# A change to a kernel

A Trainium2 kernel in Tile for eight cores. Each change is traced through the code before it is run; then its result is given, and at the end why.

## The reference

~~~python
import numpy as np
import jax
import jax.numpy as jnp
def _softmax(x, axis=-1):
    return jax.nn.softmax(x, axis=axis)
def _gelu(x):
    return jax.nn.gelu(x, approximate=True)
def _silu(x):
    return jax.nn.silu(x)
def _sigmoid(x):
    return jax.nn.sigmoid(x)
def _layernorm(x, axis=-1, eps=1e-05):
    m = jnp.mean(x, axis=axis, keepdims=True)
    v = jnp.var(x, axis=axis, keepdims=True)
    return (x - m) / jnp.sqrt(v + eps)
def _scatter_add(tgt, idx, src, axis=0):
    return tgt.at[idx].add(src)
def _segment_sum(src, seg, n):
    return jax.ops.segment_sum(src, seg, n)
kernel_name = 'mk_flamingo_gated_d1_seqx_r4_1cbab5'
def setup_float32(seed: int=0):
    np.random.seed(seed)
    _w = jnp.asarray
    def _rec_inputs():
        import jax
        import jax.numpy as jnp
        _rk = jax.random.key(0)
        x = -0.0002928 + 1 * jax.random.normal(jax.random.fold_in(_rk, 1), (2, 1024, 256), jnp.float32)
        _lenS = 1024 - jax.random.randint(jax.random.fold_in(_rk, 7), (2,), 0, max(1, 1024 // 4) + 1, jnp.int32)
        _lenS2 = 64 - jax.random.randint(jax.random.fold_in(_rk, 8), (2,), 0, max(1, 64 // 4) + 1, jnp.int32)
        _ctx_1024P = jax.random.normal(jax.random.fold_in(_rk, 11), (2, 16, 256), jnp.float32)
        _ctx_1024c = jax.random.dirichlet(jax.random.fold_in(_rk, 511), 0.3 * jnp.ones((16,), jnp.float32), (2, 64))
        _ctx_1024t = jnp.einsum('bsk,bkd->bsd', _ctx_1024c, _ctx_1024P)
        _ctx_1024t = _ctx_1024t * jax.lax.rsqrt(jnp.mean(jnp.square(_ctx_1024t)) + 1e-12) * 0.953939
        ctx_1024 = -1.39393e-06 + 0.999914 * (_ctx_1024t + 0.3 * jax.random.normal(jax.random.fold_in(_rk, 611), (2, 64, 256), jnp.float32))
        _g = jax.random.normal(jax.random.fold_in(_rk, 9001), (2, 1), jnp.float32)
        _g = jnp.sign(_g) * jnp.maximum(jnp.abs(_g), 1.0) + (_g == 0) * 1.0
        g_xattn = _g[0]
        g_ffn = _g[1]
        return (x, ctx_1024, g_xattn, g_ffn)
    x, ctx_1024, g_xattn, g_ffn = _rec_inputs()
    def _L0_xattn_setup():
        import jax, jax.numpy as jnp
        import numpy as np
        B, N, D_MODEL, H, DH = (2, 512, 256, 16, 64)
        SCALE = DH ** (-0.5)
        key = jax.random.key(0)
        ks = jax.random.split(key, 6)
        def lin(k, fan_in, shape):
            return jax.random.normal(k, shape, dtype=jnp.float32) / np.sqrt(fan_in)
        return {'x': jax.random.normal(ks[0], (B, N, D_MODEL), dtype=jnp.float32), 'context': jax.random.normal(ks[1], (B, N, D_MODEL), dtype=jnp.float32), 'Wq': lin(ks[2], D_MODEL, (D_MODEL, H * DH)), 'Wk': lin(ks[3], D_MODEL, (D_MODEL, H * DH)), 'Wv': lin(ks[4], D_MODEL, (D_MODEL, H * DH)), 'Wo': lin(ks[5], H * DH, (H * DH, D_MODEL)), 'bo': jnp.zeros((D_MODEL,), dtype=jnp.float32)}
    _L0_xattn_all = _L0_xattn_setup()
    _L0_xattn_in = {k: v for k, v in _L0_xattn_all.items() if k in ('Wq', 'Wk', 'Wv', 'Wo', 'bo')}
    del _L0_xattn_all
    def _L0_ffn_setup():
        import jax, jax.numpy as jnp
        import numpy as np
        B, T, H = (8, 512, 256)
        F = 1024
        E = 8
        TOP_K = 2
        key = jax.random.key(0)
        ks = jax.random.split(key, 6)
        s_h = 1.0 / np.sqrt(H)
        s_f = 1.0 / np.sqrt(F)
        return {'hidden_states': jax.random.normal(ks[0], (B, T, H), dtype=jnp.float32), 'gate_w': jax.random.uniform(ks[1], (H, E), minval=-s_h, maxval=s_h, dtype=jnp.float32), 'w1': jax.random.uniform(ks[2], (E, H, F), minval=-s_h, maxval=s_h, dtype=jnp.float32), 'b1': jax.random.uniform(ks[3], (E, F), minval=-s_h, maxval=s_h, dtype=jnp.float32), 'w2': jax.random.uniform(ks[4], (E, F, H), minval=-s_f, maxval=s_f, dtype=jnp.float32), 'b2': jax.random.uniform(ks[5], (E, H), minval=-s_f, maxval=s_f, dtype=jnp.float32)}
    _L0_ffn_all = _L0_ffn_setup()
    _L0_ffn_in = {k: v for k, v in _L0_ffn_all.items() if k in ('gate_w', 'w1', 'b1', 'w2', 'b2')}
    del _L0_ffn_all
    return {'x': x, 'ctx_1024': ctx_1024, 'g_xattn': g_xattn, 'g_ffn': g_ffn, 'L0_xattn_Wq': _L0_xattn_in['Wq'], 'L0_xattn_Wk': _L0_xattn_in['Wk'], 'L0_xattn_Wv': _L0_xattn_in['Wv'], 'L0_xattn_Wo': _L0_xattn_in['Wo'], 'L0_xattn_bo': _L0_xattn_in['bo'], 'L0_ffn_gate_w': _L0_ffn_in['gate_w'], 'L0_ffn_w1': _L0_ffn_in['w1'], 'L0_ffn_b1': _L0_ffn_in['b1'], 'L0_ffn_w2': _L0_ffn_in['w2'], 'L0_ffn_b2': _L0_ffn_in['b2']}
def reference_float32(x, ctx_1024, g_xattn, g_ffn, L0_xattn_Wq, L0_xattn_Wk, L0_xattn_Wv, L0_xattn_Wo, L0_xattn_bo, L0_ffn_gate_w, L0_ffn_w1, L0_ffn_b1, L0_ffn_w2, L0_ffn_b2):
    import jax
    import jax.numpy as jnp
    def _L0_xattn_ref(x, context, Wq, Wk, Wv, Wo, bo):
        import jax, jax.numpy as jnp
        import numpy as np
        B, N, D_MODEL, H, DH = (2, 512, 256, 16, 64)
        SCALE = DH ** (-0.5)
        b, n, _ = x.shape
        m = context.shape[1]
        q = (x @ Wq).reshape(b, n, H, DH)
        k = (context @ Wk * SCALE).reshape(b, m, H, DH)
        v = (context @ Wv).reshape(b, m, H, DH)
        scores = jnp.einsum('bihd,bjhd->bhij', q, k)
        attn = jax.nn.softmax(scores, axis=-1)
        out = jnp.einsum('bhij,bjhd->bihd', attn, v)
        out = out.reshape(b, n, H * DH)
        return out @ Wo + bo
    def _L0_ffn_ref(hidden_states, gate_w, w1, b1, w2, b2):
        import jax, jax.numpy as jnp
        import numpy as np
        B, T, H = (8, 512, 256)
        F = 1024
        E = 8
        TOP_K = 2
        b, t, h = hidden_states.shape
        seq_rep = hidden_states.mean(axis=1)
        router_logits = seq_rep @ gate_w
        probs = jax.nn.softmax(router_logits.astype(jnp.float32), axis=-1)
        top_w, top_i = jax.lax.top_k(probs, TOP_K)
        top_w = top_w / top_w.sum(axis=-1, keepdims=True)
        top_w = top_w.astype(hidden_states.dtype)
        combine = jnp.zeros((b, E), dtype=hidden_states.dtype)
        combine = combine.at[jnp.arange(b)[:, None], top_i].set(top_w)
        out = jnp.zeros_like(hidden_states)
        for e in range(E):
            hmid = jax.nn.gelu(jnp.einsum('bth,hf->btf', hidden_states, w1[e]) + b1[e], approximate=False)
            y = jnp.einsum('btf,fh->bth', hmid, w2[e]) + b2[e]
            out = out + combine[:, e][:, None, None] * y
        return out
    x = x + jnp.tanh(g_xattn[0]) * _L0_xattn_ref(_layernorm(x, axis=-1), ctx_1024, L0_xattn_Wq, L0_xattn_Wk, L0_xattn_Wv, L0_xattn_Wo, L0_xattn_bo)
    x = x + jnp.tanh(g_ffn[0]) * _L0_ffn_ref(_layernorm(x, axis=-1), L0_ffn_gate_w, L0_ffn_w1, L0_ffn_b1, L0_ffn_w2, L0_ffn_b2)
    return x
_drawn_inputs = setup_float32
def setup_float32(seed=0):
    import zlib
    import numpy as np
    out = dict(_drawn_inputs(seed))
    spreads = {'L0_xattn_bo': (0.0, 0.1)}
    factors = {'L0_ffn_b1': 7.112, 'L0_ffn_b2': 5.272}
    for name, (base, spread) in spreads.items():
        noise = np.random.default_rng([zlib.crc32(name.encode()), seed]).standard_normal(out[name].shape)
        drawn = base * np.exp(spread * noise) if base else spread * noise
        out[name] = jnp.asarray(drawn.astype(out[name].dtype))
    for name, factor in factors.items():
        out[name] = (out[name] * factor).astype(out[name].dtype)
    return out
def setup_inputs():
    return {k: jnp.asarray(v).astype(jnp.bfloat16) for k, v in setup_float32(0).items()}
def reference(**inputs):
    out = reference_float32(**{k: v.astype(jnp.float32) for k, v in inputs.items()})
    return jax.tree.map(lambda v: v.astype(jnp.bfloat16), out)
~~~

## The kernel

This version passes the check below.

~~~python
from contextlib import ExitStack
from concourse import mybir
import concourse.bass as bass
from concourse.libnrt import CoreAddress, get_dma_mask_from_physical, logical_to_physical_core_id
from concourse.masks import make_identity
BF = mybir.dt.bfloat16
F32 = mybir.dt.float32
U32 = mybir.dt.uint32
AF = mybir.ActivationFunctionType
ALU = mybir.AluOpType
AX = mybir.AxisListType
WF = 640
def input_shard_spec():
    return {"x": ("core_a", ("core_b", "hbm"), None), "ctx_1024": ("core_a", None, None)}
def nth_engine(mask, n):
    return [1 << i for i in range(16) if mask >> i & 1][n]
def kernel(tc, ins, outs):
    nc = tc.nc
    V, S, P, T = nc.vector, nc.scalar, nc.gpsimd, nc.tensor
    with (
        tc.sbuf_pool(name="sb", bufs=1) as sb,
        tc.psum_pool(name="ps", bufs=5) as ps,
        tc.psum_pool(name="po", bufs=1) as po,
        nc.allow_low_precision(reason="bf16 probabilities and residual"),
        tc.manual_schedule(),
        ExitStack() as stack,
    ):
        n_ps = [0]
        def bank(dt=F32):
            n_ps[0] += 1
            return ps.tile([128, 512 if dt == F32 else 1024], dt, tag="bank", name=f"bank{n_ps[0]}")
        def tile(shape, dt, name):
            return sb.tile(shape, dt, name=name)
        xt = tile([128, 2, 256], BF, "xt")
        ctx = tile([64, 256], BF, "ctx")
        wq = tile([128, 2, 1024], BF, "wq")
        wk = tile([128, 2, 1024], BF, "wk")
        wv = tile([128, 2, 1024], BF, "wv")
        wo = tile([128, 8, 256], BF, "wo")
        qsrc = ins["L0_xattn_Wq"].rearrange("(c p) f -> p c f", p=128)
        S.preload_act_table_set("natural_log_exp_and_others")
        nc.sync.dma_start(out=xt[:], in_=ins["x"].rearrange("o (t p) d -> p (o t) d", p=128))
        gx = tile([128, 2], BF, "gx")
        ksrc = ins["L0_xattn_Wk"].rearrange("(c p) f -> p c f", p=128)
        nc.sync.dma_start(out=wk[:, :, 0:512], in_=ksrc[:, :, 0:512])
        nc.sync.dma_start(out=ctx[:], in_=ins["ctx_1024"].rearrange("o k d -> (o k) d"))
        nc.sync.dma_start(out=wk[:, :, 512:1024], in_=ksrc[:, :, 512:1024])
        nc.sync.dma_start(out=wq[:, :, 0:512], in_=qsrc[:, :, 0:512])
        nc.sync.dma_start(out=wq[:, :, 512:1024], in_=qsrc[:, :, 512:1024])
        nc.sync.dma_start(out=gx[:, 0:1], in_=ins["g_xattn"][:].unsqueeze(0).broadcast_to([128, 1]))
        bo = tile([1, 256], BF, "bo")
        nc.sync.dma_start(out=bo[:], in_=ins["L0_xattn_bo"][:].unsqueeze(0))
        nc.sync.dma_start(out=wv[:], in_=ins["L0_xattn_Wv"].rearrange("(c p) f -> p c f", p=128))
        nc.sync.dma_start(out=wo[:], in_=ins["L0_xattn_Wo"].rearrange("(c p) f -> p c f", p=128))
        nc.sync.dma_start(out=gx[:, 1:2], in_=ins["g_ffn"][:].unsqueeze(0).broadcast_to([128, 1]))
        cw1 = tile([128, 2], F32, "cw1")
        gate = tile([128, 2, 8], BF, "gate")
        nc.sync.dma_start(out=gate[:], in_=ins["L0_ffn_gate_w"].rearrange("(c p) e -> p c e", p=128))
        b1r = tile([64, 128], BF, "b1r")
        nc.sync.dma_start(out=b1r[:], in_=ins["L0_ffn_b1"].rearrange("e (j p) -> (e j) p", p=128))
        w1p = tile([128, 8, 2, WF], BF, "w1p")
        for e in range(8):
            nc.sync.dma_start(
                out=w1p[:, e], in_=ins["L0_ffn_w1"][e].rearrange("(c p) f -> p c f", p=128)[:, :, 0:WF]
            )
        warm = tile([128, 512], BF, "warm")
        V.memset(warm[:], 0.0)
        ones = tile([128, 128], BF, "ones")
        V.memset(ones[:], 1.0)
        onesf = tile([128, 128], F32, "onesf")
        V.memset(onesf[:], 1.0)
        eps = tile([128, 1], F32, "eps")
        V.memset(eps[:], 1e-5)
        ind2 = tile([128, 2], BF, "ind2")
        V.memset(ind2[:], 0.0)
        V.memset(ind2[0:64, 0:1], 1.0)
        V.memset(ind2[64:128, 1:2], 1.0)
        onesq = tile([128, 128], BF, "onesq")
        V.memset(onesq[:], 1.0 / 256.0)
        mone = tile([128, 2], F32, "mone")
        V.memset(mone[:], -1.0)
        ident = tile([128, 128], BF, "ident")
        make_identity(nc, ident[:])
        pieces = [(0, slice(0, 256)), (1, slice(0, 160)), (1, slice(160, 256))]
        yall = [tile([128, 7, 256], BF, f"yall{t}") for t in range(2)]
        for piece in yall:
            P.memset(piece[:], 0.0)
        lall = tile([1, 4, 8], F32, "lall")
        cc = stack.enter_context(
            tc.collective(
                replica_groups=[list(range(8))], shared_outs=[lall[:, 0:3, :], *(piece[:] for piece in yall)], sems=1 + len(pieces)
            )
        )
        recv = cc.sems
        def dummies(n, cols=512):
            w = bank()
            for _ in range(n):
                T.matmul(w[:, 0:cols], lhsT=warm[:, 0:128], rhs=warm[:, 0:cols], start=True, stop=True)
        dummies(5)
        st1 = tile([128, 2, 6], F32, "st1")
        mv1 = tile([128, 2, 2], F32, "mv1")
        ln1 = tile([128, 2], F32, "ln1")
        rs1 = tile([128, 2], F32, "rs1")
        xn = tile([128, 2, 256], BF, "xn")
        xnT = tile([128, 2, 256], BF, "xnT")
        g2 = tile([128, 2], F32, "g2")
        tg = tile([128, 2], F32, "tg")
        tgbo = tile([128, 256], BF, "tgbo")
        P.memset(tgbo[:], 0.0)
        P.memset(cw1[:], 0.0)
        def tanh_gate(i):
            c = slice(i, i + 1)
            P.tensor_scalar(g2[:, c], gx[:, c], 2.0, 80.0, op0=ALU.mult, op1=ALU.min)
            S.activation(out=g2[:, c], in_=g2[:, c], func=AF.Exp)
            P.tensor_scalar(g2[:, c], g2[:, c], 1.0, None, op0=ALU.add)
            P.tensor_tensor(tg[:, c], g2[:, c], mone[:, c], op=ALU.pow)
            P.tensor_scalar(tg[:, c], tg[:, c], -2.0, 1.0, op0=ALU.mult, op1=ALU.add)
        ctxT = tile([128, 2, 64], BF, "ctxT")
        outp = [(0, slice(0, 256)), (1, slice(0, 128)), (1, slice(128, 256))]
        obank = [po.tile([128, 512], F32, tag=f"obank{n}", name=f"obank{n}") for n in range(3)]
        ob = [obank[n][:, 0 : cols.stop - cols.start] for n, (_, cols) in enumerate(outp)]
        def residual(ns=range(3)):
            for n in ns:
                t, cols = outp[n]
                T.matmul(ob[n], lhsT=ident[:], rhs=xt[:, t, cols], start=True, stop=False, skip_group_check=True)
        residual(range(2))
        dummies(1, 256)
        cp = bank(BF)
        for c in range(2):
            T.transpose(cp[:, c * 64 : (c + 1) * 64], ctx[:, c * 128 : (c + 1) * 128], ident[0:64, 0:64])
        for t in range(2):
            V.bn_stats(out=st1[:, t, :], in_=xt[:, t, :])
            V.bn_aggr(out=mv1[:, t, :], in_=st1[:, t, :])
            S.activation(out=ln1[:, t : t + 1], in_=mv1[:, t, 1:2], func=AF.Ln, bias=eps[:])
            if t == 1:
                S.copy(ctxT[:].rearrange("p c k -> p (c k)"), cp[:, 0:128])
            S.activation(out=rs1[:, t : t + 1], in_=ln1[:, t : t + 1], func=AF.Exp, scale=-0.5)
        dummies(1)
        for t in range(2):
            V.tensor_scalar(
                xn[:, t, :], xt[:, t, :], mv1[:, t, 0:1], rs1[:, t : t + 1], op0=ALU.subtract, op1=ALU.mult
            )
        def xn_transposed(t):
            tp = bank(BF)
            for c in range(2):
                T.transpose(tp[:, c * 128 : (c + 1) * 128], xn[:, t, c * 128 : (c + 1) * 128], ident[:])
            V.tensor_copy(xnT[:, :, t * 128 : (t + 1) * 128], tp[:, 0:256].rearrange("p (c k) -> p c k", c=2))
        def ctx_proj(w, between=lambda: None):
            b = [bank(), bank()]
            for j in range(8):
                if j == 4:
                    between()
                for c in range(2):
                    T.matmul(
                        b[j // 4][:, j % 4 * 64 : (j % 4 + 1) * 64],
                        lhsT=w[:, c, j * 128 : (j + 1) * 128],
                        rhs=ctxT[:, c, :],
                        start=(c == 0),
                        stop=(c == 1),
                    )
            return [x[:, 0:256] for x in b]
        def flat(ap):
            return ap.rearrange("p j k -> p (j k)")
        kT = tile([128, 8, 64], BF, "kT")
        vT = tile([128, 8, 64], BF, "vT")
        xn_transposed(0)
        kb = ctx_proj(wk, lambda: xn_transposed(1))
        S.mul(flat(kT[:, 0:4, :]), kb[0], 0.125)
        V.tensor_scalar(flat(kT[:, 4:8, :]), kb[1], 0.125, None, op0=ALU.mult)
        tanh_gate(0)
        P.tensor_scalar(tgbo[0:1, :], bo[:], tg[0:1, 0:1], None, op0=ALU.mult)
        qT = tile([128, 8, 256], BF, "qT")
        def q_tokens(g, b, toks):
            for jj in range(2):
                j = 2 * g + jj
                for c in range(2):
                    T.matmul(
                        b[:, jj * 256 + toks.start : jj * 256 + toks.stop],
                        lhsT=wq[:, c, j * 128 : (j + 1) * 128],
                        rhs=xnT[:, c, toks],
                        start=(c == 0),
                        stop=(c == 1),
                        skip_group_check=True,
                    )
        def q_copy(g, b, copy):
            copy(qT[:, 2 * g : 2 * g + 2, :].rearrange("p j k -> p (j k)"), b[:])
        def tok(t):
            return slice(t * 128, (t + 1) * 128)
        def half(h):
            return slice(h * 64, (h + 1) * 64)
        nmx = tile([128, 2, 2, 4, 2], BF, "nmx")
        rcx = tile([128, 2, 2, 2, 2, 2], BF, "rcx")
        et = tile([128, 2, 2, 2, 256], BF, "et")
        pT = tile([128, 2, 2, 2, 256], BF, "pT")
        vwo = tile([128, 2, 2, 2, 256], BF, "vwo")
        sT = {}
        kd = tile([128, 8, 2, 64], BF, "kd")
        def diagonal_keys():
            V.memset(kd[:], 0.0)
            for s in range(2):
                for par in range(2):
                    def of(x):
                        return x[half(par)].rearrange("p (u s i) k -> p u s i k", u=2, s=2)[:, :, s]
                    V.tensor_copy(of(kd[:, :, par ^ s, :]), of(kT))
        def row_max(u, b):
            for t in range(2):
                for jj in range(4):
                    T.matmul(
                        b[t][:, jj * 128 : (jj + 1) * 128],
                        lhsT=qT[:, 4 * u + jj, tok(t)],
                        rhs=kd[:, 4 * u + jj].rearrange("p h k -> p (h k)"),
                        start=True,
                        stop=True,
                    )
                V.tensor_reduce(
                    out=nmx[:, u, t].rearrange("p j h -> p (j h)"),
                    in_=b[t][:].rearrange("p (h k) -> p h k", h=8),
                    axis=AX.X,
                    op=ALU.max,
                    negate=True,
                )
        def all_scores_T(u, b):
            sT[u] = b
            for s in range(2):
                for i in range(2):
                    j = 4 * u + 2 * s + i
                    T.matmul(
                        b[s][:, i * 256 : (i + 1) * 256],
                        lhsT=kd[:, j].rearrange("p h k -> p (h k)"),
                        rhs=qT[:, j, :],
                        start=(i == 0),
                        stop=True,
                        skip_group_check=True,
                    )
        def scores_T(u, b):
            sT[u] = b
            for i in range(2):
                for s in range(2):
                    j = 4 * u + 2 * s + i
                    for par in range(2):
                        T.matmul(
                            b[s][half(par ^ s), i * 256 : (i + 1) * 256],
                            lhsT=kT[half(par), j, :],
                            rhs=qT[half(par), j, :],
                            start=(i == 0),
                            stop=True,
                            skip_group_check=True,
                        )
        wide = tile([128, 2, 2, 2, 2, 64], BF, "wide")
        def widen(columns):
            for s in range(2):
                for pos in range(2):
                    V.tensor_copy(
                        wide[:, s, :, :, pos, :], columns(s, pos).unsqueeze(3).broadcast_to([128, 2, 2, 64])
                    )
        def subtract_max(u):
            b = sT[u]
            widen(lambda s, pos: nmx[:, u, :, 2 * s : 2 * s + 2, pos].rearrange("p t i -> p i t"))
            for s in range(2):
                for i in range(2):
                    for t in range(2):
                        T.matmul(
                            b[s][:, i * 256 + t * 128 : i * 256 + t * 128 + 128],
                            lhsT=wide[:, s, i, t].rearrange("p h k -> p (h k)"),
                            rhs=ident[:],
                            start=False,
                            stop=True,
                            skip_group_check=True,
                        )
        def exps(u):
            b = sT[u]
            for s in range(2):
                S.activation(out=et[:, u, s].rearrange("p i k -> p (i k)"), in_=b[s][:], func=AF.Exp)
        def sums(u, b):
            for s in range(2):
                for t in range(2):
                    for i in range(2):
                        n = (s * 2 + t) * 2 + i
                        T.matmul(
                            b[:, 2 * n : 2 * n + 2], lhsT=et[:, u, s, i, tok(t)], rhs=ind2[:], start=True, stop=True
                        )
            return b
        def reciprocals(u, b):
            V.reciprocal(rcx[:, u].rearrange("p s t i h -> p (s t i h)"), b[:, 0:16])
        def spread(u, b):
            for s in range(2):
                for i in range(2):
                    for t in range(2):
                        n = (s * 2 + i) * 2 + t
                        for h in range(2):
                            for pos in range(2):
                                T.transpose(
                                    b[h][half(pos), n * 64 : (n + 1) * 64],
                                    rcx[half(h), u, s, t, i, pos : pos + 1].broadcast_to([64, 64]),
                                    ident[half(h), half(h)],
                                )
        def all_probs(u, b):
            widen(lambda s, pos: rcx[:, u, s, :, :, pos].rearrange("p t i -> p i t"))
            for s in range(2):
                for i in range(2):
                    for t in range(2):
                        n = (s * 2 + i) * 2 + t
                        T.transpose(
                            b[:, n * 128 : (n + 1) * 128], wide[:, s, i, t].rearrange("p h k -> p (h k)"), ident[:]
                        )
            V.tensor_tensor(
                pT[:, u].rearrange("p s i k -> p (s i k)"), et[:, u].rearrange("p s i k -> p (s i k)"), b[:], op=ALU.mult
            )
        def probs(u, h, b):
            def of(x):
                return x[:, u].rearrange("p s i (t h k) -> p (s i t) h k", t=2, h=2)[:, :, h, :]
            V.tensor_tensor(of(pT), of(et), b[h][:, 0:512].rearrange("p (n k) -> p n k", k=64), op=ALU.mult)
        def vwo_half(u, copies):
            b = [bank(), bank()]
            for i in range(2):
                for s in range(2):
                    j = 4 * u + 2 * s + i
                    for par in range(2):
                        T.matmul(
                            b[s][half(par ^ s), i * 256 : (i + 1) * 256],
                            lhsT=vT[half(par), j, :],
                            rhs=wo[half(par), j, :],
                            start=True,
                            stop=True,
                        )
            for s in range(2):
                if copies[s] is not None:
                    copies[s](vwo[:, u, s].rearrange("p i k -> p (i k)"), b[s][:])
        tc.mark_branch_hint_location("redo", 0)
        qb = [bank() for _ in range(2)]
        for t in range(2):
            for g in range(2):
                q_tokens(g, qb[g], tok(t))
                if t == 1:
                    q_copy(g, qb[g], (V.tensor_copy, S.copy)[g])
        for g in range(2, 4):
            b = bank()
            q_tokens(g, b, slice(0, 256))
            q_copy(g, b, (S.copy, V.tensor_copy)[g - 2])
        scores_T(0, [bank(), bank()])
        exps(0)
        vb = ctx_proj(wv)
        for i in range(2):
            V.tensor_scalar(flat(vT[:, 4 * i : 4 * i + 4, :]), vb[i], tg[:, 0:1], None, op0=ALU.mult)
        scores_T(1, [bank(), bank()])
        exps(1)
        def out_bias(ns=range(3)):
            for n in ns:
                t, cols = outp[n]
                T.matmul(ob[n], lhsT=ones[:], rhs=tgbo[:, cols], start=False, stop=False, skip_group_check=True)
        def attn_out(n, u):
            t, cols = outp[n]
            for s in range(2):
                for i in range(2):
                    T.matmul(
                        ob[n],
                        lhsT=pT[:, u, s, i, tok(t)],
                        rhs=vwo[:, u, s, i, cols],
                        start=False,
                        stop=(u == 1 and s == 1 and i == 1),
                        skip_group_check=True,
                    )
        reciprocals(0, sums(0, obank[2][:, 0:16]))
        out_bias(range(2))
        vwo_half(0, (S.copy, S.copy))
        sp0 = [bank(BF), bank(BF)]
        spread(0, sp0)
        s1 = sums(1, obank[2][:, 32:48])
        probs(0, 0, sp0)
        reciprocals(1, s1)
        probs(0, 1, sp0)
        clamped = tile([128, 32], BF, "clamped")
        unsafe = tile([128, 32], BF, "unsafe")
        every = rcx[:].rearrange("p u s t i h -> p (u s t i h)")
        V.tensor_scalar(clamped[:], every, 1e-30, 1e30, op0=ALU.max, op1=ALU.min)
        V.tensor_tensor(unsafe[:], clamped[:], every, op=ALU.not_equal)
        vwo_half(1, (S.copy, S.copy))
        sp1 = [bank(BF), bank(BF)]
        spread(1, sp1)
        count = bank()
        attn_out(0, 0)
        flag = tile([1, 1], U32, "flag")
        some = tile([1, 1], F32, "some")
        T.matmul(count[:, 0:32], lhsT=onesq[:], rhs=unsafe[:], start=True, stop=True)
        probs(1, 0, sp1)
        probs(1, 1, sp1)
        V.tensor_reduce(out=some[:], in_=count[0:1, 0:32], axis=AX.X, op=ALU.max)
        V.tensor_scalar(flag[:], some[:], 0.0, None, op0=ALU.is_gt)
        tanh_gate(1)
        attn_out(1, 0)
        residual(range(2, 3))
        out_bias(range(2, 3))
        attn_out(2, 0)
        for c in range(2):
            T.matmul(count[:, 32:40], lhsT=onesq[:], rhs=gate[:, c, :], start=(c == 0), stop=(c == 1))
        gatec = tile([128, 2, 8], BF, "gatec")
        V.tensor_tensor(gatec[:], gate[:], count[:, 32:40].unsqueeze(1).broadcast_to([128, 2, 8]), op=ALU.subtract)
        attn_out(0, 1)
        spare = [bank() for _ in range(4)] + [bank(BF)]
        redo = nc.values_load(
            flag[:],
            min_val=0,
            max_val=1,
            skip_runtime_bounds_check_because="a comparison gives 0 or 1",
        )
        with tc.If(redo != 0, label="redo"):
            diagonal_keys()
            for u in range(2):
                row_max(u, spare[0:2])
                all_scores_T(u, spare[2:4])
                subtract_max(u)
                exps(u)
                reciprocals(u, sums(u, spare[0]))
                all_probs(u, spare[4])
            residual()
            out_bias()
            for n in range(3):
                attn_out(n, 0)
            attn_out(0, 1)
        attn_out(1, 1)
        attn_out(2, 1)
        x2 = tile([128, 2, 256], BF, "x2")
        st2 = tile([128, 3, 6], F32, "st2")
        mv2 = tile([128, 2, 2], F32, "mv2")
        ln2 = tile([128, 2], F32, "ln2")
        rs2 = tile([128, 2], F32, "rs2")
        fill = []
        def fillers(a, b, n=512):
            w = bank()
            fill[:] = [w]
            for e in range(a, b):
                T.matmul(w[:, 0:n], lhsT=w1p[:, e, 0, 0:128], rhs=warm[:, 0:n], start=True, stop=True)
        x2n = tile([128, 2, 256], BF, "x2n")
        x2nT = tile([128, 2, 256], BF, "x2nT")
        def transposed(src, t, dst, copy):
            tp = bank(BF)
            for c in range(2):
                T.transpose(tp[:, c * 128 : (c + 1) * 128], src[:, t, c * 128 : (c + 1) * 128], ident[:])
            copy(dst[:, :, tok(t)], tp[:, 0:256].rearrange("p (c k) -> p c k", c=2))
        def ln2_apply(t):
            V.tensor_scalar(
                x2n[:, t, :], x2[:, t, :], mv2[:, t, 0:1], rs2[:, t : t + 1], op0=ALU.subtract, op1=ALU.mult
            )
        x2T = tile([128, 2, 256], BF, "x2T")
        z = tile([128, 2, 8], F32, "z")
        zb = bank()
        def logits(t):
            for c in range(2):
                T.matmul(
                    zb[:, t * 8 : t * 8 + 8], lhsT=x2T[:, c, tok(t)], rhs=gatec[:, c, :], start=(c == 0), stop=(c == 1)
                )
        S.copy(x2[:, 0, :], ob[0])
        V.bn_stats(out=st2[:, 0, :], in_=ob[0])
        S.copy(x2[:, 1, 0:128], ob[1])
        S.copy(x2[:, 1, 128:256], ob[2])
        V.bn_stats(out=st2[:, 1, :], in_=ob[1])
        V.bn_aggr(out=mv2[:, 0, :], in_=st2[:, 0, :])
        V.bn_stats(out=st2[:, 2, :], in_=ob[2])
        tps = [bank(BF) for _ in range(3)]
        for t in range(2):
            for c in range(2):
                T.transpose(tps[t + t * c][:, c * 128 : (c + 1) * 128], x2[:, t, c * 128 : (c + 1) * 128], ident[:])
        S.copy(x2T[:, 0, tok(1)], tps[1][:, 0:128])
        S.copy(x2T[:, :, tok(0)], tps[0][:, 0:256].rearrange("p (c k) -> p c k", c=2))
        V.tensor_copy(x2T[:, 1, tok(1)], tps[2][:, 128:256])
        V.bn_aggr(out=mv2[:, 1, :], in_=st2[:, 1:3, :])
        S.activation(out=ln2[:], in_=mv2[:, :, 1], func=AF.Ln, bias=eps[:])
        S.activation(out=rs2[:], in_=ln2[:], func=AF.Exp, scale=-0.5)
        logits(0)
        fillers(0, 1)
        logits(1)
        fillers(1, 2)
        V.tensor_scalar(z[:].rearrange("p t e -> p (t e)"), zb[:, 0:16], 1.0 / 1024.0, None, op0=ALU.mult)
        S.preload_act_table(AF.Gelu)
        lg = bank()
        for t in range(2):
            T.matmul(lg[0:1, 0:8], lhsT=rs2[:, t : t + 1], rhs=z[:, t, :], start=(t == 0), stop=(t == 1))
        fillers(2, 4)
        V.tensor_copy(lall[:, 3, :], lg[0:1, 0:8])
        b2b = tile([128, 8, 256], BF, "b2b")
        V.memset(b2b[0:1, 0, 0:1], 0.0)
        nc.sync.dma_start(out=b2b[:], in_=ins["L0_ffn_b2"][:].unsqueeze(0).broadcast_to([128, 8, 256]))
        ln2_apply(0)
        tp1 = bank(BF)
        T.transpose(tp1[:, 0:64], b1r[:], ident[0:64, 0:64])
        b1T = tile([128, 64], F32, "b1T")
        S.copy(b1T[:], tp1[:, 0:64])
        for arm in tc.SwitchCoreId([mybir.EngineType.Pool], n=128):
            rank = arm.logical % 8
            sends = []
            for slot in range(3):
                peer = rank // 4 * 4 + (rank - 1 - slot) % 4
                phys = logical_to_physical_core_id(arm.logical - rank + peer, arm.node_id_4)
                mask = get_dma_mask_from_physical(arm.pa.phys, phys)
                sends.append(
                    bass.RemoteDMATransfer(
                        dma_engine_mask=nth_engine(mask, slot),
                        srcs=[lall[:, 3, :]],
                        dsts=[
                            bass.Dst(
                                lall[:, slot, :],
                                rid=arm.pa.rid,
                                pnc=CoreAddress.from_physical(phys).pnc,
                                write_sem=recv[0].sem,
                            )
                        ],
                        alu_op=bass.HOSTGEN_ALU_COPY,
                    )
                )
            cc.remote_dma_fused(sends)
        cc.wait_inc(recv[0], 3, acquire=[lall[:, 0:3, :]])
        ln2_apply(1)
        transposed(x2n, 0, x2nT, S.copy)
        transposed(x2n, 1, x2nT, S.copy)
        fillers(4, 7)
        fillers(7, 8, 64)
        logit = tile([1, 8], F32, "logit")
        V.tensor_reduce(out=logit[:], in_=lall[:].rearrange("p r e -> p e r"), axis=AX.X, op=ALU.add)
        top = tile([1, 8], F32, "top")
        V.max(top[:], logit[:])
        idx = tile([1, 8], U32, "idx")
        V.max_index(idx[:], top[:], logit[:])
        def load_idx(eng):
            return nc.values_load_multi_w_load_instructions(
                idx[0:1, 0:2],
                engines=(eng.engine,),
                min_val=0,
                max_val=7,
                skip_runtime_bounds_check_because="max_index over 8 values returns 0..7",
            )[1]
        w1r = tile([128, 2, 2, 1024 - WF], BF, "w1r")
        w2s = tile([128, 2, 8, 256], BF, "w2s")
        es = load_idx(nc.sync)
        def load_w2(k, c):
            nc.sync.dma_start(
                out=w2s[:, k, c],
                in_=ins["L0_ffn_w2"][bass.ds(es[k], 1)].rearrange("o (c p) f -> p (o c) f", p=128)[:, c],
            )
        def load_w1(k):
            nc.sync.dma_start(
                out=w1r[:, k],
                in_=ins["L0_ffn_w1"][bass.ds(es[k], 1)].rearrange("o (c p) f -> p (o c) f", p=128)[:, :, WF:1024],
            )
        for k in range(2):
            load_w1(k)
        load_w2(0, slice(0, 4))
        load_w2(0, slice(4, 8))
        load_w2(1, slice(0, 4))
        load_w2(1, slice(4, 8))
        b1s = tile([128, 2, 8], F32, "b1s")
        ev = load_idx(V)
        for k in range(2):
            V.tensor_copy(b1s[:, k, :], b1T[:, bass.ds(ev[k] * 8, 8)])
        eg = load_idx(P)
        d = tile([1, 1], F32, "d")
        V.tensor_sub(d[:], top[:, 0:1], top[:, 1:2])
        hT = tile([128, 2, 8, 256], BF, "hT")
        ep = load_idx(T)
        cw = tile([128, 2], F32, "cw")
        fused = ((1, (2, 3)), (0, (4, 5)), (0, (6, 7)), (1, (6, 7)))
        def ffn1(k, js):
            fuse = (k, js) in fused
            whole = bank()
            b = [whole[:, 0:256], whole[:, 256:512] if fuse or js[0] != 0 else bank()[:, 0:256]]
            for jj, j in enumerate(js):
                for c in range(2):
                    if j * 128 < WF:
                        w = w1p[:, bass.ds(ep[k], 1), c, j * 128 : (j + 1) * 128].rearrange("p o f -> p (o f)")
                    else:
                        w = w1r[:, k, c, j * 128 - WF : (j + 1) * 128 - WF]
                    T.matmul(b[jj], lhsT=w, rhs=x2nT[:, c, :], start=(c == 0), stop=(c == 1))
            if not fuse:
                for jj, j in enumerate(js):
                    S.activation(
                        out=hT[:, k, j, :], in_=b[jj], func=AF.Gelu, bias=b1s[:, k, j : j + 1]
                    )
            else:
                pre = tile([128, 2, 256], F32, f"pre{k}{js[0]}")
                V.tensor_tensor(
                    pre[:],
                    whole[:].rearrange("p (j k) -> p j k", j=2),
                    b1s[:, k, js[0] : js[0] + 2].unsqueeze(2).broadcast_to([128, 2, 256]),
                    op=ALU.add,
                )
                S.activation(out=hT[:, k, js[0] : js[0] + 2, :], in_=pre[:], func=AF.Gelu)
        th = tile([1, 1], F32, "th")
        for k in range(2):
            for js in ((0, 1), (2, 3)):
                ffn1(k, js)
                if (k, js) == (0, (0, 1)):
                    S.activation(out=th[:], in_=d[:], func=AF.Tanh, scale=0.5)
                if (k, js) == (0, (2, 3)):
                    V.tensor_scalar(cw1[0:1, 0:1], th[:], 0.5, 0.5, op0=ALU.mult, op1=ALU.add)
                    V.tensor_scalar(cw1[0:1, 1:2], th[:], -0.5, 0.5, op0=ALU.mult, op1=ALU.add)
        cb = bank()
        T.matmul(cb[:, 0:2], lhsT=onesf[:], rhs=cw1[:], start=True, stop=True)
        V.tensor_scalar(cw[:], cb[:, 0:2], tg[:, 1:2], None, op0=ALU.mult)
        acc = tile([128, 2, 256], F32, "acc")
        y = [tile([128, 256], BF, f"y{t}") for t in range(2)]
        first = [obank[t][:, 0:256] for t in range(2)]
        b2t = tile([128, 256], BF, "b2t")
        x2b = tile([128, 2, 256], F32, "x2b")
        def weighted_b2():
            def row(k):
                return b2b[:, bass.ds(eg[k], 1), :].rearrange("p o f -> p (o f)")
            P.tensor_scalar(b2t[:], row(1), cw[:, 1:2], None, op0=ALU.mult)
            for t in range(2):
                P.tensor_tensor(x2b[:, t, :], x2[:, t, :], b2t[:], op=ALU.add)
        def add_b2(t):
            row = b2b[:, bass.ds(ev[0], 1), :].rearrange("p o f -> p (o f)")
            V.scalar_tensor_tensor(x2b[:, t, :], row, cw[:, 0:1], x2b[:, t, :], op0=ALU.mult, op1=ALU.add)
        def ffn2_first(t, js):
            for j in js:
                T.matmul(
                    first[t],
                    lhsT=hT[:, 0, j, tok(t)],
                    rhs=w2s[:, 0, j, :],
                    start=(j == 0),
                    stop=(j == 7),
                    skip_group_check=True,
                )
        second = {}
        def ffn2_second(i, js=range(8)):
            t, cols = pieces[i]
            if 0 in js:
                second[i] = bank()[:, 0 : cols.stop - cols.start]
            b = second[i]
            for j in js:
                T.matmul(b, lhsT=hT[:, 1, j, tok(t)], rhs=w2s[:, 1, j, cols], start=(j == 0), stop=(j == 7), skip_group_check=True)
            if 7 in js:
                V.scalar_tensor_tensor(y[t][:, cols], b, cw[:, 1:2], acc[:, t, cols], op0=ALU.mult, op1=ALU.add)
        weighted_b2()
        ffn1(1, (4,))
        ffn1(0, (4, 5))
        ffn1(0, (6, 7))
        ffn1(1, (5,))
        ffn1(1, (6, 7))
        def accumulate(t):
            V.scalar_tensor_tensor(acc[:, t, :], first[t], cw[:, 0:1], x2b[:, t, :], op0=ALU.mult, op1=ALU.add)
        add_b2(0)
        add_b2(1)
        ffn2_first(0, range(6))
        ffn2_first(1, range(1))
        ffn2_first(0, range(6, 8))
        accumulate(0)
        ffn2_second(0, range(4))
        ffn2_first(1, range(1, 2))
        ffn2_second(0, range(4, 8))
        ffn2_first(1, range(2, 8))
        accumulate(1)
        ffn2_second(1)
        ffn2_second(2)
        for arm in tc.SwitchCoreId([mybir.EngineType.Pool], n=128):
            rank = arm.logical % 8
            root = logical_to_physical_core_id(arm.logical - rank, arm.node_id_4)
            if rank:
                to = CoreAddress.from_physical(root)
                for i, (t, cols) in enumerate(pieces):
                    cc.remote_dma(
                        yall[t][:, rank - 1, cols],
                        y[t][:, cols],
                        remote_sem=recv[1 + i],
                        pid=to.pnc,
                        routing_id=arm.pa.rid,
                        dma_engine_mask=get_dma_mask_from_physical(arm.pa.phys, root),
                    )
            else:
                peers = [logical_to_physical_core_id(arm.logical + r, arm.node_id_4) for r in range(1, 8)]
                n_inc = sum(get_dma_mask_from_physical(p, arm.pa.phys).bit_count() for p in peers)
                for i, (t, cols) in enumerate(pieces):
                    cc.wait_inc(recv[1 + i], n_inc, acquire=[yall[t][:, :, cols]])
        odst = outs[0].rearrange("b (r t p) d -> p (b r) t d", p=128, t=2)
        for t in range(2):
            S.dma_start(out=odst[:, 0, t, :], in_=y[t][:])
        for t in range(2):
            nc.sync.dma_start(out=odst[:, 1:8, t, :], in_=yall[t][:])
~~~

## The check

Each version is built for the chip and then run in the instruction-level simulator with its race detector on. The run must end, and the outputs must be finite and agree with the reference within bounds. A version can fail by a data race, a semaphore race, a deadlock, NaN or inf, wrong values, a read of memory that it has not written, or a refusal by the build. The simulator fills memory that was never written with NaN and refuses most reads of bytes that still belong to an earlier tile. Tile gives a tile its slot at its first write; tiles of one tag take their slots in the order in which the code first writes them, while other ready work may be reordered; a deadlock over slots is found when the kernel is built.

## Change 1, to the kernel above

~~~diff
--- before.py
+++ after.py
@@ -35,6 +35,7 @@
         ctx = tile([64, 256], BF, "ctx")
         wq = tile([128, 2, 1024], BF, "wq")
         wk = tile([128, 2, 1024], BF, "wk")
+        b2p = tile([128, 8, 256], BF, "b2p")
         wv = tile([128, 2, 1024], BF, "wv")
         wo = tile([128, 8, 256], BF, "wo")
         qsrc = ins["L0_xattn_Wq"].rearrange("(c p) f -> p c f", p=128)
@@ -50,10 +51,12 @@
         nc.sync.dma_start(out=gx[:, 0:1], in_=ins["g_xattn"][:].unsqueeze(0).broadcast_to([128, 1]))
         bo = tile([1, 256], BF, "bo")
         nc.sync.dma_start(out=bo[:], in_=ins["L0_xattn_bo"][:].unsqueeze(0))
+        nc.sync.dma_start(out=b2p[0:1], in_=ins["L0_ffn_b2"][:].unsqueeze(0))
         nc.sync.dma_start(out=wv[:], in_=ins["L0_xattn_Wv"].rearrange("(c p) f -> p c f", p=128))
         nc.sync.dma_start(out=wo[:], in_=ins["L0_xattn_Wo"].rearrange("(c p) f -> p c f", p=128))
-        nc.sync.dma_start(out=gx[:, 1:2], in_=ins["g_ffn"][:].unsqueeze(0).broadcast_to([128, 1]))
-        cw1 = tile([128, 2], F32, "cw1")
+        nc.sync.dma_start(out=gx[0:1, 1:2], in_=ins["g_ffn"][:].unsqueeze(0))
+        cw1 = tile([1, 2], F32, "cw1")
+        cwb = tile([128, 4], BF, "cwb")
         gate = tile([128, 2, 8], BF, "gate")
         nc.sync.dma_start(out=gate[:], in_=ins["L0_ffn_gate_w"].rearrange("(c p) e -> p c e", p=128))
         b1r = tile([64, 128], BF, "b1r")
@@ -67,8 +70,6 @@
         V.memset(warm[:], 0.0)
         ones = tile([128, 128], BF, "ones")
         V.memset(ones[:], 1.0)
-        onesf = tile([128, 128], F32, "onesf")
-        V.memset(onesf[:], 1.0)
         eps = tile([128, 1], F32, "eps")
         V.memset(eps[:], 1e-5)
         ind2 = tile([128, 2], BF, "ind2")
@@ -77,6 +78,7 @@
         V.memset(ind2[64:128, 1:2], 1.0)
         onesq = tile([128, 128], BF, "onesq")
         V.memset(onesq[:], 1.0 / 256.0)
+        V.memset(b2p[:], 0.0)
         mone = tile([128, 2], F32, "mone")
         V.memset(mone[:], -1.0)
         ident = tile([128, 128], BF, "ident")
@@ -107,14 +109,20 @@
         tg = tile([128, 2], F32, "tg")
         tgbo = tile([128, 256], BF, "tgbo")
         P.memset(tgbo[:], 0.0)
-        P.memset(cw1[:], 0.0)
+        P.memset(cwb[:], 0.0)
+        hg = tile([1, 2], F32, "hg")
         def tanh_gate(i):
+            p = slice(0, 1) if i else slice(0, 128)
             c = slice(i, i + 1)
-            P.tensor_scalar(g2[:, c], gx[:, c], 2.0, 80.0, op0=ALU.mult, op1=ALU.min)
-            S.activation(out=g2[:, c], in_=g2[:, c], func=AF.Exp)
-            P.tensor_scalar(g2[:, c], g2[:, c], 1.0, None, op0=ALU.add)
-            P.tensor_tensor(tg[:, c], g2[:, c], mone[:, c], op=ALU.pow)
-            P.tensor_scalar(tg[:, c], tg[:, c], -2.0, 1.0, op0=ALU.mult, op1=ALU.add)
+            P.tensor_scalar(g2[p, c], gx[p, c], 2.0, 80.0, op0=ALU.mult, op1=ALU.min)
+            S.activation(out=g2[p, c], in_=g2[p, c], func=AF.Exp)
+            P.tensor_scalar(g2[p, c], g2[p, c], 1.0, None, op0=ALU.add)
+            P.tensor_tensor(tg[p, c], g2[p, c], mone[p, c], op=ALU.pow)
+            if i:
+                P.tensor_scalar(hg[:, 0:1], tg[p, c], -1.0, 0.5, op0=ALU.mult, op1=ALU.add)
+                P.tensor_scalar(hg[:, 1:2], tg[p, c], -0.5, None, op0=ALU.add)
+            else:
+                P.tensor_scalar(tg[p, c], tg[p, c], -2.0, 1.0, op0=ALU.mult, op1=ALU.add)
         ctxT = tile([128, 2, 64], BF, "ctxT")
         outp = [(0, slice(0, 256)), (1, slice(0, 128)), (1, slice(128, 256))]
         obank = [po.tile([128, 512], F32, tag=f"obank{n}", name=f"obank{n}") for n in range(3)]
@@ -462,12 +470,12 @@
                 T.transpose(tps[t + t * c][:, c * 128 : (c + 1) * 128], x2[:, t, c * 128 : (c + 1) * 128], ident[:])
         S.copy(x2T[:, 0, tok(1)], tps[1][:, 0:128])
         S.copy(x2T[:, :, tok(0)], tps[0][:, 0:256].rearrange("p (c k) -> p c k", c=2))
+        V.bn_aggr(out=mv2[:, 1, :], in_=st2[:, 1:3, :])
         V.tensor_copy(x2T[:, 1, tok(1)], tps[2][:, 128:256])
-        V.bn_aggr(out=mv2[:, 1, :], in_=st2[:, 1:3, :])
         S.activation(out=ln2[:], in_=mv2[:, :, 1], func=AF.Ln, bias=eps[:])
         S.activation(out=rs2[:], in_=ln2[:], func=AF.Exp, scale=-0.5)
+        fillers(0, 1)
         logits(0)
-        fillers(0, 1)
         logits(1)
         fillers(1, 2)
         V.tensor_scalar(z[:].rearrange("p t e -> p (t e)"), zb[:, 0:16], 1.0 / 1024.0, None, op0=ALU.mult)
@@ -475,11 +483,20 @@
         lg = bank()
         for t in range(2):
             T.matmul(lg[0:1, 0:8], lhsT=rs2[:, t : t + 1], rhs=z[:, t, :], start=(t == 0), stop=(t == 1))
-        fillers(2, 4)
+        b2b = tile([128, 8, 256], BF, "b2b")
+        bb = [obank[n][:] for n in range(3)] + [bank()[:]]
+        def broadcast_b2(n):
+            T.matmul(
+                bb[n], lhsT=ones[:], rhs=b2p[:, 2 * n : 2 * n + 2, :].rearrange("p e f -> p (e f)"), start=True, stop=True
+            )
+        def copy_b2(n, copy):
+            copy(b2b[:, 2 * n : 2 * n + 2, :].rearrange("p e f -> p (e f)"), bb[n])
+        broadcast_b2(3)
+        broadcast_b2(0)
         V.tensor_copy(lall[:, 3, :], lg[0:1, 0:8])
-        b2b = tile([128, 8, 256], BF, "b2b")
-        V.memset(b2b[0:1, 0, 0:1], 0.0)
-        nc.sync.dma_start(out=b2b[:], in_=ins["L0_ffn_b2"][:].unsqueeze(0).broadcast_to([128, 8, 256]))
+        w2p = tile([128, 8, 256], BF, "w2p")
+        V.memset(w2p[0:1, 0, 0:1], 0.0)
+        nc.sync.dma_start(out=w2p[:], in_=ins["L0_ffn_w2"][:, 0:128, :].rearrange("e p f -> p e f"))
         ln2_apply(0)
         tp1 = bank(BF)
         T.transpose(tp1[:, 0:64], b1r[:], ident[0:64, 0:64])
@@ -512,7 +529,10 @@
         ln2_apply(1)
         transposed(x2n, 0, x2nT, S.copy)
         transposed(x2n, 1, x2nT, S.copy)
-        fillers(4, 7)
+        copy_b2(3, S.copy)
+        broadcast_b2(1)
+        broadcast_b2(2)
+        fillers(4, 5)
         fillers(7, 8, 64)
         logit = tile([1, 8], F32, "logit")
         V.tensor_reduce(out=logit[:], in_=lall[:].rearrange("p r e -> p e r"), axis=AX.X, op=ALU.add)
@@ -543,9 +563,9 @@
             )
         for k in range(2):
             load_w1(k)
-        load_w2(0, slice(0, 4))
+        load_w2(0, slice(1, 4))
         load_w2(0, slice(4, 8))
-        load_w2(1, slice(0, 4))
+        load_w2(1, slice(1, 4))
         load_w2(1, slice(4, 8))
         b1s = tile([128, 2, 8], F32, "b1s")
         ev = load_idx(V)
@@ -590,11 +610,16 @@
                 if (k, js) == (0, (0, 1)):
                     S.activation(out=th[:], in_=d[:], func=AF.Tanh, scale=0.5)
                 if (k, js) == (0, (2, 3)):
-                    V.tensor_scalar(cw1[0:1, 0:1], th[:], 0.5, 0.5, op0=ALU.mult, op1=ALU.add)
-                    V.tensor_scalar(cw1[0:1, 1:2], th[:], -0.5, 0.5, op0=ALU.mult, op1=ALU.add)
+                    copy_b2(0, V.tensor_copy)
+                    copy_b2(1, V.tensor_copy)
+                    V.tensor_scalar(cw1[:, 0:1], th[:], hg[:, 0:1], hg[:, 0:1], op0=ALU.mult, op1=ALU.add)
+                    V.tensor_scalar(cw1[:, 1:2], th[:], hg[:, 1:2], hg[:, 0:1], op0=ALU.mult, op1=ALU.add)
+                    V.tensor_copy(cwb[0:1, 0:2], cw1[:])
+                    V.tensor_tensor(cwb[0:1, 2:4], cw1[:], cwb[0:1, 0:2], op=ALU.subtract)
+                    copy_b2(2, V.tensor_copy)
         cb = bank()
-        T.matmul(cb[:, 0:2], lhsT=onesf[:], rhs=cw1[:], start=True, stop=True)
-        V.tensor_scalar(cw[:], cb[:, 0:2], tg[:, 1:2], None, op0=ALU.mult)
+        T.matmul(cb[:, 0:4], lhsT=ones[:], rhs=cwb[:], start=True, stop=True)
+        V.tensor_reduce(out=cw[:], in_=cb[:, 0:4].rearrange("p (h k) -> p k h", h=2), axis=AX.X, op=ALU.add)
         acc = tile([128, 2, 256], F32, "acc")
         y = [tile([128, 256], BF, f"y{t}") for t in range(2)]
         first = [obank[t][:, 0:256] for t in range(2)]
@@ -609,12 +634,16 @@
         def add_b2(t):
             row = b2b[:, bass.ds(ev[0], 1), :].rearrange("p o f -> p (o f)")
             V.scalar_tensor_tensor(x2b[:, t, :], row, cw[:, 0:1], x2b[:, t, :], op0=ALU.mult, op1=ALU.add)
+        def w2(k, j, cols):
+            if j == 0:
+                return w2p[:, bass.ds(ep[k], 1), cols].rearrange("p o f -> p (o f)")
+            return w2s[:, k, j, cols]
         def ffn2_first(t, js):
             for j in js:
                 T.matmul(
                     first[t],
                     lhsT=hT[:, 0, j, tok(t)],
-                    rhs=w2s[:, 0, j, :],
+                    rhs=w2(0, j, slice(0, 256)),
                     start=(j == 0),
                     stop=(j == 7),
                     skip_group_check=True,
@@ -626,7 +655,7 @@
                 second[i] = bank()[:, 0 : cols.stop - cols.start]
             b = second[i]
             for j in js:
-                T.matmul(b, lhsT=hT[:, 1, j, tok(t)], rhs=w2s[:, 1, j, cols], start=(j == 0), stop=(j == 7), skip_group_check=True)
+                T.matmul(b, lhsT=hT[:, 1, j, tok(t)], rhs=w2(1, j, cols), start=(j == 0), stop=(j == 7), skip_group_check=True)
             if 7 in js:
                 V.scalar_tensor_tensor(y[t][:, cols], b, cw[:, 1:2], acc[:, t, cols], op0=ALU.mult, op1=ALU.add)
         weighted_b2()
~~~

### Trace

1. The diff in order.
 - New `b2p` [128, 8, 256] BF.
 - DMA of `L0_ffn_b2` into `b2p[0:1]`; `gx[0:1, 1:2]` only; `cw1` becomes [1, 2]; `cwb` [128, 4] BF.
 - `onesf` and its memset are removed.
 - `V.memset(b2p[:], 0.0)` follows the `onesq` memset.
 - `cwb` memset on GpSimd; `hg` [1, 2]; `tanh_gate(1)` works on partition 0 only.
 - `bn_aggr` swaps with a copy, and `fillers(0, 1)` with `logits(0)`.
 - `fillers(2, 4)` gives way to `broadcast_b2` into `obank` 0 to 2 and one pool bank; `b2b` is now filled by copies; `w2p` [128, 8, 256] is loaded by DMA.
 - `copy_b2(3)`, `broadcast_b2(1)`, `broadcast_b2(2)`, shorter fillers.
 - `load_w2` starts at chunk 1.
 - Combine weights come from `hg`, are split into two bf16 parts, and are summed after a matmul.
 - `w2(k, j, cols)` selects `w2p` for j = 0.

2. Gate arithmetic. With r = 1/(1 + exp(2g)), tanh is 1 - 2r. `hg[:, 0:1]` is -r + 0.5 = tanh/2, and `hg[:, 1:2]` is r - 0.5 = -tanh/2. The weights become th·tanh/2 + tanh/2 and -th·tanh/2 + tanh/2. These equal the former `0.5 ± 0.5 th` times `tg[:, 1:2]`. The algebra is right.

3. Does anything still read partitions 1 to 127 of `gx[:, 1:2]` or `tg[:, 1:2]`? The old reader, `V.tensor_scalar(cw[:], cb[:, 0:2], tg[:, 1:2], ...)`, is gone. `vT` reads `tg[:, 0:1]`, and `tgbo` reads `tg[0:1, 0:1]`; both come from `tanh_gate(0)` on all 128 partitions. No unwritten byte is read here.

4. Weight broadcast. `P.memset(cwb[:], 0.0)` fills all four columns, then Vector writes `cwb[0:1, 0:2]` as the rounded part and `cwb[0:1, 2:4]` as the remainder. The matmul with bf16 `ones` sums 128 partitions, of which 127 are zero. `cb[:, 0:4]` viewed as `p k h` pairs columns k and k + 2, so `cw` is rounded part plus remainder. Both pointer scalars from `hg` are F32, and the Trainium skill's rule for the Vector engine requires two pointer scalars to share a dtype. `onesf` has no remaining use. This closes.

5. Pool banks, five slots. First writes run `tps[0..2]`, the fillers(0,1) bank, `zb`, the fillers(1,2) bank, `lg`, `bb[3]`, `tp1`, two transposed banks, the fillers(4,5) bank, the fillers(7,8) bank. The fillers(1,2) bank can take one of the `tps` slots, freed by the `x2T` copies that precede it. `lg` and `bb[3]` take the next ones. The two transposed banks reuse the fillers(0,1) slot and that of `zb`, which is read by the `z` scaling. The bank of fillers(4,5) can take the fillers(1,2) slot. The bank of fillers(7,8) follows the `lg` slot, read by `V.tensor_copy(lall[:, 3, :], ...)`. `bb[3]` is read by `copy_b2(3, S.copy)` before the later FFN banks. No reader sits behind a matmul that needs its slot.

6. `obank` reuse. `broadcast_b2(0)` writes all 512 columns of `obank[0]` after `S.copy(x2[:, 0, :], ob[0])` and `bn_stats`. `broadcast_b2(1)` and `(2)` come after the readers of `ob[1]` and `ob[2]`; the `sums` columns in `obank[2]` were read by `reciprocals` earlier. `first` uses `obank[0]` and `[1]` only after `copy_b2(0)` and `copy_b2(1)` in the code. Each output is 512 fp32, one 2 KiB bank, with `start=True`. Is `b2b` fully filled? Copies 3, 0, 1, 2 cover experts 6–7, 0–1, 2–3, 4–5, all before `weighted_b2`. This closes.

7. `w2p` holds rows 0 to 127 of every expert as `p e f`. For j = 0 the old operand was chunk c = 0 of `(c p)`, the same rows. `bass.ds(ep[k], 1)` uses the Tensor engine's registers, loaded earlier and used likewise in `ffn1`. `w2s[:, k, 0]` is no longer written, and `w2` never returns it. Chunks 1 to 7 come from slices (1, 4) and (4, 8). This closes.

8. Space. `b2p` and `w2p` add 4 KiB each per partition, less 512 bytes for `onesf`. The large tiles (`w1p` 20 KiB, four 4 KiB projections, `w2s` and `hT` 8 KiB each, `yall` 7 KiB and the rest) come nowhere near 208 KiB.

9. `b2p` contents. In the code, `nc.sync.dma_start(out=b2p[0:1], in_=ins["L0_ffn_b2"][:].unsqueeze(0))` stands among the input loads, ahead of the `wv` load. `V.memset(b2p[:], 0.0)` stands after the `onesq` memset, further down. Is the memset restricted to partitions 1 to 127? It is `b2p[:]`, which includes partition 0. Both touch partition 0, all 8 × 256 elements.

10. Which write survives? Tile records write-after-write dependencies in the order the code traces them, so the memset waits for the DMA's completion and then clears what landed. Could `tc.manual_schedule()` let the memset go first because Vector is idle early? The dependency comes from the traced order, so the later-traced memset depends on the DMA; there is no dependency in the other direction. The two writes are therefore ordered, not racing, and the last is the zero.

11. Does any later line refill `b2p`? Its only other mention is `rhs=b2p[:, 2 * n : 2 * n + 2, :]` in `broadcast_b2`. All four matmuls thus produce zeros, and `b2b` is zero for every expert. Nothing here is NaN or unwritten, and Vector's wait on the DMA is finite because that DMA depends on no Vector work.

12. Effect on the output. `b2t` = `b2b[expert]`·cw is zero, so `x2b` equals `x2`; `add_b2` also adds zero. The term tanh(g)·Σ combine·b2 vanishes. b2 is uniform within ±1/32 times 5.272, about ±0.165, spread 0.095. With weights summing to 1 and two experts, the combined spread is at least about 0.067. |g| is at least 1, so tanh is at least 0.76 in size: the missing term is about 0.05 or more in rms, with peaks near 0.1, on an output of order 1. bf16 rounding of such an output is several times smaller. The error is the same for every token in a batch, and it does not average away. The exact bounds are not printed, but b2 was scaled up in the setup, which makes its loss a visible one.

13. Remaining places. The `bn_aggr` swap keeps its inputs `st2[:, 1:3]` written by the earlier `bn_stats`, and its result read by the later Ln. Moving `fillers(0, 1)` ahead of `logits(0)` only shifts a bank that step 5 counted.

14. Weighing. The banks, gate, weights and `w2p` all close. The one fault is certain on every schedule: the memset of `b2p[:]` follows the load into `b2p[0:1]` and clears the bias. The run should end with finite outputs lacking the second-layer bias, so wrong values are forecast; the only doubt is how loose the bounds are.

Verdict before the run: it gives wrong values (chance of passing: 5 in 100).

### Result

The version gave wrong values.

~~~text
AssertionError: relative error 5.635098e-02 > 2e-2
assert 0.056350975719893885 < 0.02
~~~

## Trying a fix

Steps 9 and 10 found this fault: `V.memset(b2p[:], 0.0)` clears the loaded bias. The relative error of 5.635098e-02, over the bound 2e-2, is likely step 12's missing term. The repair must put the clearing ahead of the load, so that the load has the last write to partition 0.

~~~diff
--- before.py
+++ after.py
@@ -37,4 +37,5 @@
         wk = tile([128, 2, 1024], BF, "wk")
         b2p = tile([128, 8, 256], BF, "b2p")
+        V.memset(b2p[:], 0.0)
         wv = tile([128, 2, 1024], BF, "wv")
         wo = tile([128, 8, 256], BF, "wo")
@@ -79,5 +80,4 @@
         onesq = tile([128, 128], BF, "onesq")
         V.memset(onesq[:], 1.0 / 256.0)
-        V.memset(b2p[:], 0.0)
         mone = tile([128, 2], F32, "mone")
         V.memset(mone[:], -1.0)
~~~

The load of `L0_ffn_b2` now waits for the memset and leaves the bias in partition 0 and zeros in the other 127, so the matmuls with `ones` copy each row exactly. The DMA gains a wait on Vector, whose memset depends on nothing, so no cycle can form. Space and bank counts are unchanged. What remains is a value error elsewhere that the missing bias hid; the gate, split weights and `w2p` were recounted and hold. Chance of passing: 93 in 100.

The patched version passed the check.

The run confirms that clearing `b2p` before its load restores the bias, and that gate, weights and `w2p` hold within the bounds; it was not run on a chip. The patch cures the fault and keeps the whole change. It gives up the early issue of that load: it, and the loads behind it on the sync queue, may now wait for Vector's memset.

## Why change 1 failed

Tile keeps two writes of the same bytes in the order in which the code writes them. Before the change no tile was cleared whole after a row of it was loaded: `b2b` came from one broadcast DMA over all 128 partitions, behind a memset of one element, and `P.memset(tgbo[:], 0.0)` stood ahead of the write to its row.

A chip would give the same wrong result, since the generated waits impose the same order of writes there (not run).

The trace in hindsight. The forecast was right, by the right cause. Steps 9 to 11 decided it, and they hold. Step 12's estimate of about 0.05 on an output of order 1 agrees in size with the reported error, and the doubt of step 14 about loose bounds is settled by the limit 0.02. The conclusions of steps 2 to 7 are supported by the patched version, which keeps those lines and passed.

One slip. Step 5 lists `tp1` but gives it no slot, although `tp1` is first written after `bb[3]` and needs a slot before the two transposed banks do, so its account of which slots the later banks reuse is off from there on. Its list also starts at `tps`, after the five `spare` banks that hold the slots first. Its conclusion stands, since both versions were built and ran to the end.

To carry over. When a padded tile is cleared whole and one row is loaded, check that the clear is written before the load: Tile keeps the written order, so a later full memset erases the row without any race being reported.
